# A change to a kernel

A Trainium2 kernel in raw Bass. Each change is traced through the code before it is run; then its result is given, and at the end why.

## The inputs

From the reference program:

~~~python
kernel_name = 'mk_conv_seq_d1_conv_nchw512_a3f8e4'
_drawn_inputs = setup_inputs
def setup_inputs(seed: int = 0):
    np.random.seed(seed)
    _w = jnp.asarray
    def _rec_inputs():
        import jax
        import jax.numpy as jnp
        _gk = jax.random.key(seed)
        x = -9.26e-05 + 0.9999 * jax.random.normal(jax.random.fold_in(_gk, 1), (8, 512, 96, 96), jnp.float32)
        return x
    x = _rec_inputs()
    def _L0_conv_setup():
        import jax, jax.numpy as jnp
        import numpy as np
        NEG_INF = -jnp.inf
        key = jax.random.key(seed)
        ks = jax.random.split(key, 8)
        B, C, H, W = (8, 512, 96, 96)
        IC = max(1, C // 8)
        s = 1.0 / np.sqrt(C)
        x = jax.random.normal(ks[0], (B, C, H, W), dtype=jnp.float32)
        Wq = jax.random.normal(ks[1], (IC, C), dtype=jnp.float32) * s
        bq = jax.random.normal(ks[2], (IC,), dtype=jnp.float32) * s
        Wk = jax.random.normal(ks[3], (IC, C), dtype=jnp.float32) * s
        bk = jax.random.normal(ks[4], (IC,), dtype=jnp.float32) * s
        Wv = jax.random.normal(ks[5], (C, C), dtype=jnp.float32) * s
        bv = jax.random.normal(ks[6], (C,), dtype=jnp.float32) * s
        gamma = jnp.full((1,), 0.5, dtype=jnp.float32)
        return {'x': x, 'Wq': Wq, 'bq': bq, 'Wk': Wk, 'bk': bk, 'Wv': Wv, 'bv': bv, 'gamma': gamma}
    _L0_conv_all = _L0_conv_setup()
    _L0_conv_in = {k: v for k, v in _L0_conv_all.items() if k in ('Wq', 'bq', 'Wk', 'bk', 'Wv', 'bv', 'gamma', )}
    del _L0_conv_all
    return {
        "x": x,
        "L0_conv_Wq": _L0_conv_in["Wq"],
        "L0_conv_bq": _L0_conv_in["bq"],
        "L0_conv_Wk": _L0_conv_in["Wk"],
        "L0_conv_bk": _L0_conv_in["bk"],
        "L0_conv_Wv": _L0_conv_in["Wv"],
        "L0_conv_bv": _L0_conv_in["bv"],
        "L0_conv_gamma": _L0_conv_in["gamma"],
    }
def setup_inputs(seed=0):
    import zlib
    import numpy as np
    out = dict(_drawn_inputs(seed))
    spreads = {}
    factors = {'L0_conv_bk': 8.0, 'L0_conv_bv': 2.693}
    for name, (base, spread) in spreads.items():
        noise = np.random.default_rng([zlib.crc32(name.encode()), seed]).standard_normal(out[name].shape)
        drawn = base * np.exp(spread * noise) if base else spread * noise
        out[name] = jnp.asarray(drawn.astype(out[name].dtype))
    for name, factor in factors.items():
        out[name] = (out[name] * factor).astype(out[name].dtype)
    return out
~~~

## The kernel

This version passes the check below.

~~~python
from contextlib import ExitStack
import numpy as np
import concourse.bass as bass
from concourse import mybir
F32 = mybir.dt.float32
F32R = mybir.dt.float32r
ALU = mybir.AluOpType
ACT = mybir.ActivationFunctionType
AX_X = mybir.AxisListType.X
P = 128
MASKED = -3.0e38
BANK = 512
def build_program(nc, x, wkq_t, bias_kq, wv_t, bv, gamma, ident, diag, out):
    B, C, H, W = x.shape
    values = nc.dram_tensor("values", (B, C // P, H * W, P), F32).ap()
    cross_attention(nc, x, wkq_t, bias_kq, wv_t, bv, gamma, ident, diag, values, out)
def cross_attention(nc, x, wkq_t, bias_kq, wv_t, bv_d, gamma_d, ident_d, diag_d, values, out):
    B, C, H, W = x.shape
    KT = C // P
    CT = C // P
    IC = wkq_t.shape[1] // 2
    BP = 2 * P
    NB = H * W // BP
    R = 4
    RW = R * W
    NG = H // R
    CH = 2 * R
    NCH = H // CH
    NU = H // R
    UNITS = CT * 2 * NU
    SLOTS = 6
    AHEAD = SLOTS - 1
    ROWS_Q = 4
    EXP_FIRST, EXP_LAST = 1, 7
    NORM_FIRST = 9
    PASS_FIRST = 12
    PER_CT = (NB - PASS_FIRST) // CT
    COL_BLOCKS = 2
    ROW_GAP = NU // (PER_CT - COL_BLOCKS)
    assert H == W and NB * BP == H * W and UNITS % SLOTS == 0 and PASS_FIRST + PER_CT * CT == NB
    assert 4 * RW <= 3 * R * P and CT % 2 == 0 and NCH == 12 and NG % 2 == 0
    with ExitStack() as ctx:
        def sb(name, shape, dt=F32):
            return ctx.enter_context(nc.sbuf_tensor(name, shape, dt))
        def sem(name):
            return ctx.enter_context(nc.semaphore(name))
        e_row = sb("e_row", [W, H, W])
        e_col = sb("e_col", [H, W, H])
        kq_all = sb("kq_all", [2 * IC, H, W])
        y = sb("y", [P, H, W])
        w_hi = sb("w_hi", [P, KT, C], F32R)
        w_lo = sb("w_lo", [P, KT, C], F32R)
        kq_hi = sb("kq_hi", [P, KT, 2 * IC], F32R)
        kq_lo = sb("kq_lo", [P, KT, 2 * IC], F32R)
        x_in = [sb(f"x_in{p}", [P, KT, BP]) for p in range(2)]
        x_hi = [sb(f"x_hi{p}", [P, KT, BP], F32R) for p in range(2)]
        x_lo = [sb(f"x_lo{p}", [P, KT, BP], F32R) for p in range(2)]
        v_out = [sb(f"v_out{t}", [P, C]) for t in range(2)]
        ring = sb("ring", [P, SLOTS, R, P])
        max_row = sb("max_row", [W, H])
        max_col = sb("max_col", [H, W])
        sum_row = sb("sum_row", [W, H])
        sum_col = sb("sum_col", [H, W])
        ident = sb("ident", [P, P])
        diag = sb("diag", [H, H])
        bkq = sb("bkq", [P, 1])
        bv = sb("bv", [P, CT])
        gamma = sb("gamma", [P, 1])
        gamma_bv = sb("gamma_bv", [P, CT])
        stage = ring[:, :, :, :].rearrange("p s r c -> p (s r c)")
        def k_rows(p):
            return stage[:, p * RW:(p + 1) * RW]
        def k_cols(p):
            return stage[:, (2 + p) * RW:(3 + p) * RW]
        def sum_of(b, ct):
            return kq_all if b == B - 1 and ct % 2 else y
        y_flat = y[:, :, :].rearrange("p h w -> p (h w)")
        wv_raw = y_flat[:, 0:KT * C].rearrange("p (t o) -> p t o", t=KT)
        wkq_raw = y_flat[:, KT * C:KT * (C + 2 * IC)].rearrange("p (t o) -> p t o", t=KT)
        kq_flat = kq_all[:, :, :].rearrange("c h w -> c (h w)")
        ps = ctx.enter_context(nc.psum_tensor("ps", [P, 8, BANK], F32))
        V_BANK, KQ_BANK, ROW_BANK, COL_BANK = 0, 2, 4, 6
        params_in = sem("params_in")
        wv_scaled = sem("wv_scaled")
        hi_split = sem("hi_split")
        lo_split = sem("lo_split")
        bias_scaled = sem("bias_scaled")
        x_loaded = [sem(f"x_loaded{p}") for p in range(2)]
        x_hi_done = sem("x_hi_done")
        x_lo_done = sem("x_lo_done")
        v_mm = [sem(f"v_mm{t}") for t in range(2)]
        v_kept = [sem(f"v_kept{t}") for t in range(2)]
        v_stored = [sem(f"v_stored{t}") for t in range(2)]
        kq_mm = sem("kq_mm")
        kq_kept = sem("kq_kept")
        zeros_laid = sem("zeros_laid")
        k_rows_laid = sem("k_rows_laid")
        k_cols_laid = sem("k_cols_laid")
        e_row_mm = sem("e_row_mm")
        e_col_mm = sem("e_col_mm")
        e_row_kept = sem("e_row_kept")
        e_col_kept = sem("e_col_kept")
        max_done = sem("max_done")
        stat_turned = sem("stat_turned")
        joint_done = sem("joint_done")
        shifted = sem("shifted")
        exp_done = sem("exp_done")
        sum_done = sem("sum_done")
        total_done = sem("total_done")
        inv_done = sem("inv_done")
        scaled_row = sem("scaled_row")
        scaled_col = sem("scaled_col")
        p_row_turned = [sem(f"p_row_turned{p}") for p in range(2)]
        p_col_turned = [sem(f"p_col_turned{p}") for p in range(2)]
        p_row_kept = [sem(f"p_row_kept{p}") for p in range(2)]
        p_col_kept = [sem(f"p_col_kept{p}") for p in range(2)]
        v_in = [sem(f"v_in{s}") for s in range(SLOTS)]
        att_mm = sem("att_mm")
        att_kept = sem("att_kept")
        y_loaded = sem("y_loaded")
        y2_loaded = sem("y2_loaded")
        out_stored = [sem(f"out_stored{q}") for q in range(ROWS_Q)]
        def chunk_of(e, c):
            return e[:, c * CH:(c + 1) * CH, :]
        def blocks_before(ct, rows, u):
            first = PASS_FIRST + ct * PER_CT
            if not rows:
                return [first + i for i in range(COL_BLOCKS)] if u == 0 else []
            i, rest = divmod(u, ROW_GAP)
            return [first + COL_BLOCKS + i] if rest == 0 else []
        block_ = ctx.enter_context(nc.Block())
        @block_.sync
        def _(sp):
            def load_x(n):
                b, i = divmod(n, NB)
                if b == B:
                    return
                if n >= 2:
                    sp.wait_ge(x_hi_done, n - 1)
                    sp.wait_ge(x_lo_done, n - 1)
                sp.dma_start(x_in[n % 2][:, :, :],
                             x[b].rearrange("(t p) h w -> p t (h w)", p=P)[:, :, i * BP:(i + 1) * BP]
                             ).then_inc(x_loaded[n % 2], 16)
            def store_values(n):
                b, i = divmod(n, NB)
                for t in range(2):
                    sp.wait_ge(v_kept[t], n + 1)
                    sp.dma_start(values[b].rearrange("t n c -> n t c")[i * BP + t * P:i * BP + (t + 1) * P, :, :],
                                 v_out[t][:, :].rearrange("p (t c) -> p t c", t=CT)).then_inc(v_stored[t], 16)
            def load_values(m):
                b, k = divmod(m, UNITS)
                ct, u = divmod(k, 2 * NU)
                rows, u = divmod(u, NU)
                s = m % SLOTS
                if m >= SLOTS:
                    sp.wait_ge(att_mm, m - SLOTS + 1)
                v = values[b, ct].rearrange("(h w) c -> h w c", w=W)
                if rows:
                    src = v[u * R:(u + 1) * R, :, :].rearrange("r w c -> w r c")
                else:
                    src = v[:, u * R:(u + 1) * R, :]
                sp.dma_start(ring[0:H, s, :, :], src).then_inc(v_in[s], 16)
            def load_y(b, ct, r):
                into = sum_of(b, ct)
                sp.dma_start(into[:, r * R:(r + 1) * R, :],
                             x[b, ct * P:(ct + 1) * P, r * R:(r + 1) * R, :]
                             ).then_inc(y_loaded if into is y else y2_loaded, 16)
            def store_y(b, ct, r):
                sp.wait_ge(att_kept, b * UNITS + ct * 2 * NU + NU + r + 1)
                sp.dma_start(out[b, ct * P:(ct + 1) * P, r * R:(r + 1) * R, :],
                             sum_of(b, ct)[:, r * R:(r + 1) * R, :]).then_inc(out_stored[r % ROWS_Q], 16)
            def reload_y(b, ct, r):
                sp.wait_ge(out_stored[r % ROWS_Q], (b * CT + ct) * (NU // ROWS_Q) * 16 + (r // ROWS_Q + 1) * 16)
                if b == B - 1:
                    load_y(b, ct + 2, r)
                elif ct + 1 < CT:
                    load_y(b, ct + 1, r)
                else:
                    load_y(b + 1, 0, r)
            sp.dma_start(wv_raw, wv_t.rearrange("(t p) o -> p t o", p=P)).then_inc(params_in, 16)
            sp.dma_start(wkq_raw, wkq_t.rearrange("(t p) o -> p t o", p=P)).then_inc(params_in, 16)
            sp.dma_start(gamma[:, :], gamma_d).then_inc(params_in, 16)
            sp.dma_start(bkq[:, :], bias_kq).then_inc(params_in, 16)
            sp.dma_start(bv[:, :], bv_d).then_inc(params_in, 16)
            sp.dma_start(ident[:, :], ident_d).then_inc(params_in, 16)
            sp.dma_start(diag[:, :], diag_d).then_inc(params_in, 16)
            load_x(0)
            load_x(1)
            for n in range(NB):
                load_x(n + 2)
                store_values(n)
                if n == 2:
                    sp.wait_ge(lo_split, 2)
                    for r in range(NU):
                        load_y(0, 0, r)
            for b in range(B):
                more = b + 1 < B
                next_n = (b + 1) * NB
                first = b * UNITS
                def block(i):
                    if more:
                        load_x(next_n + i + 2)
                        store_values(next_n + i)
                block(0)
                for t in range(2):
                    sp.wait_ge(v_stored[t], (b + 1) * NB * 16)
                sp.wait_ge(e_row_mm, (b + 1) * NG)
                sp.wait_ge(e_col_mm, (b + 1) * NG)
                for m in range(AHEAD):
                    load_values(first + m)
                if not more:
                    for r in range(NU):
                        load_y(b, 1, r)
                for i in range(1, PASS_FIRST):
                    block(i)
                def end_pass(ct):
                    store_y(b, ct, NU - 1)
                    if more:
                        for r in range(NU - ROWS_Q, NU):
                            reload_y(b, ct, r)
                for k in range(UNITS):
                    ct, u = divmod(k, 2 * NU)
                    rows, u = divmod(u, NU)
                    began = blocks_before(ct, rows, u) if more else []
                    for i in began:
                        load_x(next_n + i + 2)
                    if k + AHEAD < UNITS:
                        load_values(first + k + AHEAD)
                    if rows and u >= 1:
                        store_y(b, ct, u - 1)
                    if more and rows and u >= ROWS_Q:
                        reload_y(b, ct, u - ROWS_Q)
                    if not rows and u == 0 and ct:
                        end_pass(ct - 1)
                    if not more and not rows and 0 < ct < CT - 1:
                        reload_y(b, ct - 1, u)
                    for i in began:
                        store_values(next_n + i)
                end_pass(CT - 1)
            for q in range(ROWS_Q):
                sp.wait_ge(out_stored[q], B * CT * (NU // ROWS_Q) * 16)
            for t in range(2):
                sp.wait_ge(v_stored[t], B * NB * 16)
        @block_.tensor
        def _(pe):
            pe.wait_ge(params_in, 7 * 16)
            pe.wait_ge(hi_split, 2)
            pe.wait_ge(lo_split, 2)
            def block(n):
                p = n % 2
                pe.wait_ge(x_hi_done, n + 1)
                pe.wait_ge(x_lo_done, n + 1)
                for t in range(2):
                    at = slice(t * P, (t + 1) * P)
                    pe.wait_ge(v_kept[t], n)
                    i = 0
                    for k in range(KT):
                        for v, w in ((x_hi, w_hi), (x_hi, w_lo), (x_lo, w_hi)):
                            mm = nc.tensor.matmul(ps[:, V_BANK + t, 0:C], v[p][:, k, at], w[:, k, :],
                                                  start=(i == 0), stop=(i == 3 * KT - 1))
                            i += 1
                    mm.then_inc(v_mm[t], 1)
                pe.wait_ge(kq_kept, max(n - 1, 0))
                i = 0
                for k in range(KT):
                    for w, v in ((kq_hi, x_hi), (kq_hi, x_lo), (kq_lo, x_hi)):
                        mm = nc.tensor.matmul(ps[:, KQ_BANK + p, 0:BP], w[:, k, :], v[p][:, k, :],
                                              start=(i == 0), stop=(i == 3 * KT - 1))
                        i += 1
                mm.then_inc(kq_mm, 1)
            def energies(b):
                pe.wait_ge(att_kept, b * UNITS)
                pe.wait_ge(kq_kept, (b + 1) * NB)
                for g in range(NG):
                    p, at = g % 2, b * NG + g
                    pe.wait_ge(k_rows_laid, at + 1)
                    pe.wait_ge(e_row_kept, max(at - 1, 0))
                    for r in range(R):
                        mm = nc.tensor.matmul(ps[0:W, ROW_BANK + p, r * W:(r + 1) * W], kq_all[:, g * R + r, :],
                                              k_rows(p)[:, r * W:(r + 1) * W], start=True, stop=True)
                    mm.then_inc(e_row_mm, 1)
                    pe.wait_ge(k_cols_laid, at + 1)
                    pe.wait_ge(e_col_kept, max(at - 1, 0))
                    for r in range(R):
                        mm = nc.tensor.matmul(ps[0:H, COL_BANK + p, r * H:(r + 1) * H], kq_all[:, :, g * R + r],
                                              k_cols(p)[:, r * H:(r + 1) * H], start=True, stop=True)
                    mm.then_inc(e_col_mm, 1)
            def turn_stats(row, col):
                nc.tensor.transpose(ps[0:H, ROW_BANK, 0:W], row[:, :], ident[0:W, 0:W]).then_inc(stat_turned, 1)
                nc.tensor.transpose(ps[0:W, COL_BANK, 0:H], col[:, :], ident[0:H, 0:H]).then_inc(stat_turned, 1)
            def turn_probs(b, c):
                at = b * NCH + c
                pe.wait_ge(scaled_row, at + 1)
                for p in range(2):
                    pe.wait_ge(p_row_kept[p], at)
                    for r in range(R):
                        mm = nc.tensor.transpose(ps[0:W, ROW_BANK + p, r * W:(r + 1) * W],
                                                 e_row[:, c * CH + p * R + r, :], ident[0:W, 0:W])
                    mm.then_inc(p_row_turned[p], 1)
                pe.wait_ge(scaled_col, at + 1)
                for p in range(2):
                    pe.wait_ge(p_col_kept[p], at)
                    for r in range(R):
                        mm = nc.tensor.transpose(ps[0:H, COL_BANK + p, r * H:(r + 1) * H],
                                                 e_col[:, c * CH + p * R + r, :], ident[0:H, 0:H])
                    mm.then_inc(p_col_turned[p], 1)
            def attend(m, rows, u):
                s, bank = m % SLOTS, ROW_BANK + m % 4
                a = e_row if rows else e_col
                pe.wait_ge(v_in[s], (m // SLOTS + 1) * 16)
                pe.wait_ge(att_kept, max(m - 3, 0))
                for r in range(R):
                    mm = nc.tensor.matmul(ps[:, bank, r * W:(r + 1) * W], ring[0:H, s, r, :],
                                          a[:, u * R + r, :], start=True, stop=True)
                mm.then_inc(att_mm, 1)
            for n in range(NB):
                block(n)
            for b in range(B):
                def beside(i):
                    if b + 1 < B:
                        block((b + 1) * NB + i)
                energies(b)
                beside(0)
                pe.wait_ge(max_done, (b + 1) * NG * 2)
                turn_stats(max_row, max_col)
                for i in range(EXP_FIRST, EXP_LAST + 1):
                    beside(i)
                pe.wait_ge(sum_done, (b + 1) * NCH * 2)
                turn_stats(sum_row, sum_col)
                beside(EXP_LAST + 1)
                for c in range(NCH):
                    turn_probs(b, c)
                    if c % 4 == 3:
                        beside(NORM_FIRST + c // 4)
                for p in range(2):
                    pe.wait_ge(p_row_kept[p], (b + 1) * NCH)
                    pe.wait_ge(p_col_kept[p], (b + 1) * NCH)
                for k in range(UNITS):
                    ct, u = divmod(k, 2 * NU)
                    rows, u = divmod(u, NU)
                    for i in blocks_before(ct, rows, u):
                        beside(i)
                    attend(b * UNITS + k, rows, u)
        @block_.scalar
        def _(act):
            act.wait_ge(params_in, 7 * 16)
            nc.scalar.activation(kq_hi[:, :, :], wkq_raw, ACT.Copy).then_inc(hi_split, 1)
            act.wait_ge(wv_scaled, 1)
            nc.scalar.activation(w_hi[:, :, :], wv_raw, ACT.Copy).then_inc(hi_split, 1)
            def split(n):
                p = n % 2
                act.wait_ge(x_loaded[p], (n // 2 + 1) * 16)
                act.wait_ge(v_mm[1], max(n - 1, 0))
                act.wait_ge(kq_mm, max(n - 1, 0))
                nc.scalar.activation(x_hi[p][:, :, :], x_in[p][:, :, :], ACT.Copy).then_inc(x_hi_done, 1)
            def block(n):
                i = n % NB
                if n + 1 < B * NB:
                    split(n + 1)
                act.wait_ge(v_mm[0], n + 1)
                act.wait_ge(v_stored[0], n * 16)
                nc.scalar.activation(v_out[0][:, :], ps[:, V_BANK, 0:C], ACT.Copy).then_inc(v_kept[0], 1)
                act.wait_ge(kq_mm, n + 1)
                nc.scalar.activation(kq_flat[:, i * BP:(i + 1) * BP], ps[:, KQ_BANK + n % 2, 0:BP],
                                     ACT.Identity, bias=bkq[:, 0:1], scale=1.0).then_inc(kq_kept, 1)
            def lay_keys(b, g):
                p, at = g % 2, b * NG + g
                act.wait_ge(e_row_mm, max(at - 1, 0))
                nc.scalar.activation(k_rows(p)[IC:2 * IC, :],
                                     kq_flat[0:IC, g * RW:(g + 1) * RW], ACT.Copy).then_inc(k_rows_laid, 1)
                act.wait_ge(e_col_mm, max(at - 1, 0))
                nc.scalar.activation(k_cols(p)[IC:2 * IC, :].rearrange("c (r h) -> c r h", r=R),
                                     kq_all[0:IC, :, g * R:(g + 1) * R].rearrange("c h r -> c r h"),
                                     ACT.Copy).then_inc(k_cols_laid, 1)
            def energies(b):
                act.wait_ge(kq_kept, (b + 1) * NB)
                act.wait_ge(zeros_laid, b + 1)
                lay_keys(b, 0)
                act.wait_ge(att_mm, b * UNITS)
                for g in range(NG):
                    if g + 1 < NG:
                        lay_keys(b, g + 1)
                    act.wait_ge(e_row_mm, b * NG + g + 1)
                    nc.scalar.activation(e_row[:, g * R:(g + 1) * R, :].rearrange("w h v -> w (h v)"),
                                         ps[0:W, ROW_BANK + g % 2, 0:RW], ACT.Copy).then_inc(e_row_kept, 1)
            def exps(b, c):
                for j, e in enumerate((e_row, e_col)):
                    act.wait_ge(shifted, (b * NCH + c) * 2 + j + 1)
                    nc.scalar.activation(chunk_of(e, c), chunk_of(e, c), ACT.Exp).then_inc(exp_done, 1)
            def keep_rows(b, c):
                for p in range(2):
                    act.wait_ge(p_row_turned[p], b * NCH + c + 1)
                    at = c * CH + p * R
                    nc.scalar.activation(e_row[:, at:at + R, :].rearrange("v h w -> v (h w)"),
                                         ps[0:W, ROW_BANK + p, 0:RW], ACT.Copy).then_inc(p_row_kept[p], 1)
            split(0)
            for n in range(NB):
                block(n)
            for b in range(B):
                def beside(i):
                    if b + 1 < B:
                        block((b + 1) * NB + i)
                energies(b)
                beside(0)
                c = 0
                for i in range(EXP_FIRST, EXP_LAST + 1):
                    beside(i)
                    while c * (EXP_LAST - EXP_FIRST + 1) < NCH * (i - EXP_FIRST + 1):
                        exps(b, c)
                        c += 1
                beside(EXP_LAST + 1)
                for c in range(NCH):
                    keep_rows(b, c)
                    if c % 4 == 3:
                        beside(NORM_FIRST + c // 4)
                for i in range(PASS_FIRST, NB):
                    beside(i)
        @block_.vector
        def _(dve):
            dve.wait_ge(params_in, 7 * 16)
            nc.vector.tensor_scalar(wv_raw, wv_raw, gamma[:, 0:1], None, ALU.mult).then_inc(wv_scaled, 1)
            nc.vector.tensor_scalar(gamma_bv[:, :], bv[:, :], gamma[:, 0:1], None,
                                    ALU.mult).then_inc(bias_scaled, 1)
            dve.wait_ge(hi_split, 1)
            nc.vector.tensor_tensor(kq_lo[:, :, :], wkq_raw, kq_hi[:, :, :].bitcast(F32),
                                    ALU.subtract).then_inc(lo_split, 1)
            dve.wait_ge(wv_scaled, 1)
            dve.wait_ge(hi_split, 2)
            nc.vector.tensor_tensor(w_lo[:, :, :], wv_raw, w_hi[:, :, :].bitcast(F32),
                                    ALU.subtract).then_inc(lo_split, 1)
            dve.wait_ge(bias_scaled, 1)
            def split(n):
                p = n % 2
                dve.wait_ge(x_hi_done, n + 1)
                dve.wait_ge(v_mm[1], max(n - 1, 0))
                dve.wait_ge(kq_mm, max(n - 1, 0))
                nc.vector.tensor_tensor(x_lo[p][:, :, :], x_in[p][:, :, :], x_hi[p][:, :, :].bitcast(F32),
                                        ALU.subtract).then_inc(x_lo_done, 1)
            def block(n):
                if n + 1 < B * NB:
                    split(n + 1)
                dve.wait_ge(v_mm[1], n + 1)
                dve.wait_ge(v_stored[1], n * 16)
                nc.vector.tensor_copy(v_out[1][:, :], ps[:, V_BANK + 1, 0:C]).then_inc(v_kept[1], 1)
            def energies(b):
                dve.wait_ge(att_mm, b * UNITS)
                for g in range(NG):
                    at = b * NG + g
                    lines = slice(g * R, (g + 1) * R)
                    dve.wait_ge(e_col_mm, at + 1)
                    nc.vector.tensor_tensor(
                        e_col[:, lines, :], ps[0:H, COL_BANK + g % 2, 0:RW].rearrange("h (w g) -> h w g", w=R),
                        diag[:, :].unsqueeze(1).to_broadcast([H, R, H]), ALU.add).then_inc(e_col_kept, 1)
                    dve.wait_ge(e_row_kept, at + 1)
                    nc.vector.tensor_reduce(max_row[:, lines], e_row[:, lines, :], AX_X,
                                            ALU.max).then_inc(max_done, 1)
                    dve.wait_ge(e_col_kept, at + 1)
                    nc.vector.tensor_reduce(max_col[:, lines], e_col[:, lines, :], AX_X,
                                            ALU.max).then_inc(max_done, 1)
            def join_maxima(b):
                dve.wait_ge(stat_turned, b * 4 + 2)
                nc.vector.tensor_tensor(max_col[:, :], ps[0:H, ROW_BANK, 0:W], max_col[:, :],
                                        ALU.max).then_inc(joint_done, 1)
                nc.vector.tensor_tensor(max_row[:, :], ps[0:W, COL_BANK, 0:H], max_row[:, :],
                                        ALU.max).then_inc(joint_done, 1)
            def sums(b, c):
                for j, (e, total) in enumerate(((e_row, sum_row), (e_col, sum_col))):
                    dve.wait_ge(exp_done, (b * NCH + c) * 2 + j + 1)
                    nc.vector.tensor_reduce(total[:, c * CH:(c + 1) * CH], chunk_of(e, c), AX_X,
                                            ALU.add).then_inc(sum_done, 1)
            def join_sums(b):
                dve.wait_ge(stat_turned, b * 4 + 4)
                nc.vector.tensor_tensor(sum_col[:, :], ps[0:H, ROW_BANK, 0:W], sum_col[:, :],
                                        ALU.add).then_inc(total_done, 1)
                nc.vector.tensor_tensor(sum_row[:, :], ps[0:W, COL_BANK, 0:H], sum_row[:, :],
                                        ALU.add).then_inc(total_done, 1)
                dve.wait_ge(total_done, b * 2 + 2)
                nc.vector.reciprocal(sum_row[:, :], sum_row[:, :]).then_inc(inv_done, 1)
                nc.vector.reciprocal(sum_col[:, :], sum_col[:, :]).then_inc(inv_done, 1)
                dve.wait_ge(inv_done, b * 2 + 2)
            def scale_cols(c):
                nc.vector.tensor_tensor(chunk_of(e_col, c), chunk_of(e_col, c),
                                        sum_col[:, c * CH:(c + 1) * CH].unsqueeze(2).to_broadcast([H, CH, H]),
                                        ALU.mult).then_inc(scaled_col, 1)
            def keep_cols(b, c):
                for p in range(2):
                    dve.wait_ge(p_col_turned[p], b * NCH + c + 1)
                    at = c * CH + p * R
                    nc.vector.tensor_copy(e_col[:, at:at + R, :].rearrange("g w h -> g (w h)"),
                                          ps[0:H, COL_BANK + p, 0:RW]).then_inc(p_col_kept[p], 1)
            def keep_unit(b, m, ct, rows, u):
                into = sum_of(b, ct)
                got = ps[:, ROW_BANK + m % 4, 0:RW]
                dve.wait_ge(att_mm, m + 1)
                if rows:
                    part = into[:, u * R:(u + 1) * R, :].rearrange("p h w -> p (h w)")
                    nc.vector.tensor_tensor(part, got, part, ALU.add).then_inc(att_kept, 1)
                else:
                    part = into[:, :, u * R:(u + 1) * R]
                    nc.vector.scalar_tensor_tensor(part, got.rearrange("p (r h) -> p h r", r=R),
                                                   gamma_bv[:, ct:ct + 1], part, ALU.add,
                                                   ALU.add).then_inc(att_kept, 1)
            split(0)
            for n in range(NB):
                block(n)
            for b in range(B):
                def beside(i):
                    if b + 1 < B:
                        block((b + 1) * NB + i)
                energies(b)
                beside(0)
                join_maxima(b)
                c = 0
                for i in range(EXP_FIRST, EXP_LAST + 1):
                    beside(i)
                    while c * (EXP_LAST - EXP_FIRST + 1) < NCH * (i - EXP_FIRST + 1):
                        sums(b, c)
                        c += 1
                join_sums(b)
                scale_cols(0)
                beside(EXP_LAST + 1)
                for c in range(NCH):
                    if c + 1 < NCH:
                        scale_cols(c + 1)
                    keep_cols(b, c)
                    if c % 4 == 3:
                        beside(NORM_FIRST + c // 4)
                for k in range(UNITS):
                    ct, u = divmod(k, 2 * NU)
                    rows, u = divmod(u, NU)
                    for i in blocks_before(ct, rows, u):
                        beside(i)
                    if u == 0 and rows:
                        dve.wait_ge(att_kept, b * UNITS + k)
                    elif u == 0:
                        if b + 1 < B:
                            dve.wait_ge(y_loaded, (b * CT + ct + 1) * NU * 16)
                        elif ct % 2:
                            dve.wait_ge(y2_loaded, (ct // 2 + 1) * NU * 16)
                        else:
                            dve.wait_ge(y_loaded, (b * CT + ct // 2 + 1) * NU * 16)
                    keep_unit(b, b * UNITS + k, ct, rows, u)
        @block_.gpsimd
        def _(pool):
            for b in range(B):
                if b:
                    pool.wait_ge(att_mm, b * UNITS - SLOTS + 3)
                nc.gpsimd.memset(stage[0:IC, 0:4 * RW], 0.0).then_inc(zeros_laid, 1)
                pool.wait_ge(joint_done, (b + 1) * 2)
                for c in range(NCH):
                    for e, top in ((e_row, max_row), (e_col, max_col)):
                        nc.gpsimd.tensor_tensor(
                            chunk_of(e, c), chunk_of(e, c),
                            top[:, c * CH:(c + 1) * CH].unsqueeze(2).to_broadcast([H, CH, H]),
                            ALU.subtract).then_inc(shifted, 1)
                pool.wait_ge(inv_done, (b + 1) * 2)
                for c in range(NCH):
                    nc.gpsimd.tensor_tensor(
                        chunk_of(e_row, c), chunk_of(e_row, c),
                        sum_row[:, c * CH:(c + 1) * CH].unsqueeze(2).to_broadcast([W, CH, W]),
                        ALU.mult).then_inc(scaled_row, 1)
def kernel(x, L0_conv_Wq, L0_conv_bq, L0_conv_Wk, L0_conv_bk, L0_conv_Wv, L0_conv_bv, L0_conv_gamma):
    import concourse.bacc as bacc
    from concourse.bass_utils import run_bass_kernel_spmd
    x = np.ascontiguousarray(x)
    wq, wk, wv = np.asarray(L0_conv_Wq), np.asarray(L0_conv_Wk), np.asarray(L0_conv_Wv)
    side = x.shape[2]
    arrays = {
        "x": x,
        "wkq_t": np.ascontiguousarray(np.concatenate([wk, wq]).T),
        "bias_kq": np.concatenate([np.asarray(L0_conv_bk), np.asarray(L0_conv_bq)]).reshape(P, 1),
        "wv_t": np.ascontiguousarray(wv.T),
        "bv": np.ascontiguousarray(np.asarray(L0_conv_bv).reshape(-1, P).T),
        "gamma": np.ascontiguousarray(np.tile(np.asarray(L0_conv_gamma), P).reshape(P, 1)),
        "ident": np.eye(P, dtype=np.float32),
        "diag": np.where(np.eye(side, dtype=bool), np.float32(MASKED), np.float32(0)).astype(np.float32),
    }
    nc = bacc.Bacc("TRN2", target_bir_lowering=False, num_devices=1)
    args = [nc.dram_tensor(f"{n}_dram", a.shape, F32, kind="ExternalInput").ap() for n, a in arrays.items()]
    out = nc.dram_tensor("out_dram", x.shape, F32, kind="ExternalOutput").ap()
    build_program(nc, *args, out)
    r = run_bass_kernel_spmd(nc, [{f"{n}_dram": a for n, a in arrays.items()}], core_ids=[0])
    return r.results[0]["out_dram"]
~~~

## The check

Each version is built for the chip and then run in the instruction-level simulator with its race detector on. The run must end, and the outputs must be finite and agree with the reference within bounds. A version can fail by a data race, a semaphore race, a deadlock, NaN or inf, wrong values, a read of memory that it has not written, or a refusal by the build. The simulator fills memory that was never written with NaN and refuses most reads of bytes that still belong to an earlier tile.

## Change 1, to the kernel above

~~~diff
--- before.py
+++ after.py
@@ -12,9 +12,10 @@
 BANK = 512
 def build_program(nc, x, wkq_t, bias_kq, wv_t, bv, gamma, ident, diag, out):
     B, C, H, W = x.shape
+    kq_kept_out = nc.dram_tensor("keys_queries", (B, P, H * W), F32).ap()
     values = nc.dram_tensor("values", (B, C // P, H * W, P), F32).ap()
-    cross_attention(nc, x, wkq_t, bias_kq, wv_t, bv, gamma, ident, diag, values, out)
-def cross_attention(nc, x, wkq_t, bias_kq, wv_t, bv_d, gamma_d, ident_d, diag_d, values, out):
+    cross_attention(nc, x, wkq_t, bias_kq, wv_t, bv, gamma, ident, diag, kq_kept_out, values, out)
+def cross_attention(nc, x, wkq_t, bias_kq, wv_t, bv_d, gamma_d, ident_d, diag_d, keys_queries, values, out):
     B, C, H, W = x.shape
     KT = C // P
     CT = C // P
@@ -35,8 +36,8 @@
     NORM_FIRST = 9
     PASS_FIRST = 12
     PER_CT = (NB - PASS_FIRST) // CT
-    COL_BLOCKS = 2
-    ROW_GAP = NU // (PER_CT - COL_BLOCKS)
+    GAP = 2 * NU // PER_CT
+    HELD = NB - PER_CT
     assert H == W and NB * BP == H * W and UNITS % SLOTS == 0 and PASS_FIRST + PER_CT * CT == NB
     assert 4 * RW <= 3 * R * P and CT % 2 == 0 and NCH == 12 and NG % 2 == 0
     with ExitStack() as ctx:
@@ -46,8 +47,7 @@
             return ctx.enter_context(nc.semaphore(name))
         e_row = sb("e_row", [W, H, W])
         e_col = sb("e_col", [H, W, H])
-        kq_all = sb("kq_all", [2 * IC, H, W])
-        y = sb("y", [P, H, W])
+        sums_of = [sb(f"sums{p}", [P, H, W]) for p in range(2)]
         w_hi = sb("w_hi", [P, KT, C], F32R)
         w_lo = sb("w_lo", [P, KT, C], F32R)
         kq_hi = sb("kq_hi", [P, KT, 2 * IC], F32R)
@@ -55,6 +55,7 @@
         x_in = [sb(f"x_in{p}", [P, KT, BP]) for p in range(2)]
         x_hi = [sb(f"x_hi{p}", [P, KT, BP], F32R) for p in range(2)]
         x_lo = [sb(f"x_lo{p}", [P, KT, BP], F32R) for p in range(2)]
+        kq_out = sb("kq_out", [2 * IC, BP])
         v_out = [sb(f"v_out{t}", [P, C]) for t in range(2)]
         ring = sb("ring", [P, SLOTS, R, P])
         max_row = sb("max_row", [W, H])
@@ -73,11 +74,14 @@
         def k_cols(p):
             return stage[:, (2 + p) * RW:(3 + p) * RW]
         def sum_of(b, ct):
-            return kq_all if b == B - 1 and ct % 2 else y
-        y_flat = y[:, :, :].rearrange("p h w -> p (h w)")
-        wv_raw = y_flat[:, 0:KT * C].rearrange("p (t o) -> p t o", t=KT)
-        wkq_raw = y_flat[:, KT * C:KT * (C + 2 * IC)].rearrange("p (t o) -> p t o", t=KT)
-        kq_flat = kq_all[:, :, :].rearrange("c h w -> c (h w)")
+            return sums_of[(b + ct) % 2]
+        def kq_of(b):
+            return sums_of[(b + 1) % 2]
+        def flat(t):
+            return t[:, :, :].rearrange("p h w -> p (h w)")
+        raw = flat(sum_of(0, 0))
+        wv_raw = raw[:, 0:KT * C].rearrange("p (t o) -> p t o", t=KT)
+        wkq_raw = raw[:, KT * C:KT * (C + 2 * IC)].rearrange("p (t o) -> p t o", t=KT)
         ps = ctx.enter_context(nc.psum_tensor("ps", [P, 8, BANK], F32))
         V_BANK, KQ_BANK, ROW_BANK, COL_BANK = 0, 2, 4, 6
         params_in = sem("params_in")
@@ -93,6 +97,8 @@
         v_stored = [sem(f"v_stored{t}") for t in range(2)]
         kq_mm = sem("kq_mm")
         kq_kept = sem("kq_kept")
+        kq_stored = sem("kq_stored")
+        kq_loaded = sem("kq_loaded")
         zeros_laid = sem("zeros_laid")
         k_rows_laid = sem("k_rows_laid")
         k_cols_laid = sem("k_cols_laid")
@@ -117,17 +123,16 @@
         v_in = [sem(f"v_in{s}") for s in range(SLOTS)]
         att_mm = sem("att_mm")
         att_kept = sem("att_kept")
-        y_loaded = sem("y_loaded")
-        y2_loaded = sem("y2_loaded")
+        y_loaded = [sem(f"y_loaded{p}") for p in range(2)]
         out_stored = [sem(f"out_stored{q}") for q in range(ROWS_Q)]
         def chunk_of(e, c):
             return e[:, c * CH:(c + 1) * CH, :]
         def blocks_before(ct, rows, u):
-            first = PASS_FIRST + ct * PER_CT
-            if not rows:
-                return [first + i for i in range(COL_BLOCKS)] if u == 0 else []
-            i, rest = divmod(u, ROW_GAP)
-            return [first + COL_BLOCKS + i] if rest == 0 else []
+            i, rest = divmod(rows * NU + u - GAP // 2, GAP)
+            return [PASS_FIRST + ct * PER_CT + i] if rest == 0 else []
+        def held(n):
+            b, i = divmod(n, NB)
+            return max(b - 1, 0) * HELD + (min(i + 1, HELD) if b else 0)
         block_ = ctx.enter_context(nc.Block())
         @block_.sync
         def _(sp):
@@ -147,6 +152,16 @@
                     sp.wait_ge(v_kept[t], n + 1)
                     sp.dma_start(values[b].rearrange("t n c -> n t c")[i * BP + t * P:i * BP + (t + 1) * P, :, :],
                                  v_out[t][:, :].rearrange("p (t c) -> p t c", t=CT)).then_inc(v_stored[t], 16)
+            def store_kq(n):
+                b, i = divmod(n, NB)
+                if b and i < HELD:
+                    sp.wait_ge(kq_kept, n + 1)
+                    sp.dma_start(keys_queries[b, :, i * BP:(i + 1) * BP], kq_out[:, :]).then_inc(kq_stored, 16)
+            def load_kq(b):
+                for q in range(ROWS_Q):
+                    sp.wait_ge(out_stored[q], ((b - 1) * CT + CT - 1) * (NU // ROWS_Q) * 16)
+                sp.wait_ge(kq_stored, b * HELD * 16)
+                sp.dma_start(flat(kq_of(b))[:, 0:HELD * BP], keys_queries[b, :, 0:HELD * BP]).then_inc(kq_loaded, 16)
             def load_values(m):
                 b, k = divmod(m, UNITS)
                 ct, u = divmod(k, 2 * NU)
@@ -161,22 +176,15 @@
                     src = v[:, u * R:(u + 1) * R, :]
                 sp.dma_start(ring[0:H, s, :, :], src).then_inc(v_in[s], 16)
             def load_y(b, ct, r):
-                into = sum_of(b, ct)
-                sp.dma_start(into[:, r * R:(r + 1) * R, :],
+                sp.dma_start(sum_of(b, ct)[:, r * R:(r + 1) * R, :],
                              x[b, ct * P:(ct + 1) * P, r * R:(r + 1) * R, :]
-                             ).then_inc(y_loaded if into is y else y2_loaded, 16)
+                             ).then_inc(y_loaded[(b + ct) % 2], 16)
             def store_y(b, ct, r):
                 sp.wait_ge(att_kept, b * UNITS + ct * 2 * NU + NU + r + 1)
                 sp.dma_start(out[b, ct * P:(ct + 1) * P, r * R:(r + 1) * R, :],
                              sum_of(b, ct)[:, r * R:(r + 1) * R, :]).then_inc(out_stored[r % ROWS_Q], 16)
-            def reload_y(b, ct, r):
+            def landed(b, ct, r):
                 sp.wait_ge(out_stored[r % ROWS_Q], (b * CT + ct) * (NU // ROWS_Q) * 16 + (r // ROWS_Q + 1) * 16)
-                if b == B - 1:
-                    load_y(b, ct + 2, r)
-                elif ct + 1 < CT:
-                    load_y(b, ct + 1, r)
-                else:
-                    load_y(b + 1, 0, r)
             sp.dma_start(wv_raw, wv_t.rearrange("(t p) o -> p t o", p=P)).then_inc(params_in, 16)
             sp.dma_start(wkq_raw, wkq_t.rearrange("(t p) o -> p t o", p=P)).then_inc(params_in, 16)
             sp.dma_start(gamma[:, :], gamma_d).then_inc(params_in, 16)
@@ -201,23 +209,22 @@
                     if more:
                         load_x(next_n + i + 2)
                         store_values(next_n + i)
+                        store_kq(next_n + i)
                 block(0)
+                if b:
+                    for r in range(NU):
+                        landed(b - 1, CT - 1, r)
+                        load_y(b, 0, r)
                 for t in range(2):
                     sp.wait_ge(v_stored[t], (b + 1) * NB * 16)
                 sp.wait_ge(e_row_mm, (b + 1) * NG)
                 sp.wait_ge(e_col_mm, (b + 1) * NG)
                 for m in range(AHEAD):
                     load_values(first + m)
-                if not more:
-                    for r in range(NU):
-                        load_y(b, 1, r)
+                for r in range(NU):
+                    load_y(b, 1, r)
                 for i in range(1, PASS_FIRST):
                     block(i)
-                def end_pass(ct):
-                    store_y(b, ct, NU - 1)
-                    if more:
-                        for r in range(NU - ROWS_Q, NU):
-                            reload_y(b, ct, r)
                 for k in range(UNITS):
                     ct, u = divmod(k, 2 * NU)
                     rows, u = divmod(u, NU)
@@ -228,15 +235,17 @@
                         load_values(first + k + AHEAD)
                     if rows and u >= 1:
                         store_y(b, ct, u - 1)
-                    if more and rows and u >= ROWS_Q:
-                        reload_y(b, ct, u - ROWS_Q)
                     if not rows and u == 0 and ct:
-                        end_pass(ct - 1)
-                    if not more and not rows and 0 < ct < CT - 1:
-                        reload_y(b, ct - 1, u)
+                        store_y(b, ct - 1, NU - 1)
+                    if not rows and 0 < ct < CT - 1:
+                        landed(b, ct - 1, u)
+                        load_y(b, ct + 1, u)
+                    if more and not rows and ct == CT - 1 and u == GAP // 2 - 1:
+                        load_kq(b + 1)
                     for i in began:
                         store_values(next_n + i)
-                end_pass(CT - 1)
+                        store_kq(next_n + i)
+                store_y(b, CT - 1, NU - 1)
             for q in range(ROWS_Q):
                 sp.wait_ge(out_stored[q], B * CT * (NU // ROWS_Q) * 16)
             for t in range(2):
@@ -271,18 +280,21 @@
             def energies(b):
                 pe.wait_ge(att_kept, b * UNITS)
                 pe.wait_ge(kq_kept, (b + 1) * NB)
+                if b:
+                    pe.wait_ge(kq_loaded, b * 16)
+                kq = kq_of(b)
                 for g in range(NG):
                     p, at = g % 2, b * NG + g
                     pe.wait_ge(k_rows_laid, at + 1)
                     pe.wait_ge(e_row_kept, max(at - 1, 0))
                     for r in range(R):
-                        mm = nc.tensor.matmul(ps[0:W, ROW_BANK + p, r * W:(r + 1) * W], kq_all[:, g * R + r, :],
+                        mm = nc.tensor.matmul(ps[0:W, ROW_BANK + p, r * W:(r + 1) * W], kq[:, g * R + r, :],
                                               k_rows(p)[:, r * W:(r + 1) * W], start=True, stop=True)
                     mm.then_inc(e_row_mm, 1)
                     pe.wait_ge(k_cols_laid, at + 1)
                     pe.wait_ge(e_col_kept, max(at - 1, 0))
                     for r in range(R):
-                        mm = nc.tensor.matmul(ps[0:H, COL_BANK + p, r * H:(r + 1) * H], kq_all[:, :, g * R + r],
+                        mm = nc.tensor.matmul(ps[0:H, COL_BANK + p, r * H:(r + 1) * H], kq[:, :, g * R + r],
                                               k_cols(p)[:, r * H:(r + 1) * H], start=True, stop=True)
                     mm.then_inc(e_col_mm, 1)
             def turn_stats(row, col):
@@ -354,26 +366,36 @@
                 act.wait_ge(kq_mm, max(n - 1, 0))
                 nc.scalar.activation(x_hi[p][:, :, :], x_in[p][:, :, :], ACT.Copy).then_inc(x_hi_done, 1)
             def block(n):
-                i = n % NB
+                b, i = divmod(n, NB)
                 if n + 1 < B * NB:
                     split(n + 1)
                 act.wait_ge(v_mm[0], n + 1)
                 act.wait_ge(v_stored[0], n * 16)
                 nc.scalar.activation(v_out[0][:, :], ps[:, V_BANK, 0:C], ACT.Copy).then_inc(v_kept[0], 1)
                 act.wait_ge(kq_mm, n + 1)
-                nc.scalar.activation(kq_flat[:, i * BP:(i + 1) * BP], ps[:, KQ_BANK + n % 2, 0:BP],
+                if b and i < HELD:
+                    kq = kq_out[:, :]
+                    act.wait_ge(kq_stored, held(n - 1) * 16)
+                else:
+                    kq = flat(kq_of(b))[:, i * BP:(i + 1) * BP]
+                    if b and i == HELD:
+                        for q in range(ROWS_Q):
+                            act.wait_ge(out_stored[q], ((b - 1) * CT + CT - 1) * (NU // ROWS_Q) * 16)
+                nc.scalar.activation(kq, ps[:, KQ_BANK + n % 2, 0:BP],
                                      ACT.Identity, bias=bkq[:, 0:1], scale=1.0).then_inc(kq_kept, 1)
             def lay_keys(b, g):
                 p, at = g % 2, b * NG + g
                 act.wait_ge(e_row_mm, max(at - 1, 0))
                 nc.scalar.activation(k_rows(p)[IC:2 * IC, :],
-                                     kq_flat[0:IC, g * RW:(g + 1) * RW], ACT.Copy).then_inc(k_rows_laid, 1)
+                                     flat(kq_of(b))[0:IC, g * RW:(g + 1) * RW], ACT.Copy).then_inc(k_rows_laid, 1)
                 act.wait_ge(e_col_mm, max(at - 1, 0))
                 nc.scalar.activation(k_cols(p)[IC:2 * IC, :].rearrange("c (r h) -> c r h", r=R),
-                                     kq_all[0:IC, :, g * R:(g + 1) * R].rearrange("c h r -> c r h"),
+                                     kq_of(b)[0:IC, :, g * R:(g + 1) * R].rearrange("c h r -> c r h"),
                                      ACT.Copy).then_inc(k_cols_laid, 1)
             def energies(b):
                 act.wait_ge(kq_kept, (b + 1) * NB)
+                if b:
+                    act.wait_ge(kq_loaded, b * 16)
                 act.wait_ge(zeros_laid, b + 1)
                 lay_keys(b, 0)
                 act.wait_ge(att_mm, b * UNITS)
@@ -533,12 +555,7 @@
                     if u == 0 and rows:
                         dve.wait_ge(att_kept, b * UNITS + k)
                     elif u == 0:
-                        if b + 1 < B:
-                            dve.wait_ge(y_loaded, (b * CT + ct + 1) * NU * 16)
-                        elif ct % 2:
-                            dve.wait_ge(y2_loaded, (ct // 2 + 1) * NU * 16)
-                        else:
-                            dve.wait_ge(y_loaded, (b * CT + ct // 2 + 1) * NU * 16)
+                        dve.wait_ge(y_loaded[(b + ct) % 2], (b * CT // 2 + ct // 2 + 1) * NU * 16)
                     keep_unit(b, b * UNITS + k, ct, rows, u)
         @block_.gpsimd
         def _(pool):
~~~

### Trace

1. Hunks in order, with B=8, NB=36, NU=24, CT=4, UNITS=192, RW=384.
   - DRAM tensor `keys_queries` (8,128,9216) is added and passed on.
   - `COL_BLOCKS` and `ROW_GAP` are replaced by `GAP = 48//6 = 8` and `HELD = 30`.
   - `kq_all` and `y` become `sums_of[0..1]`; `kq_out` [128,256] is new.
   - `sum_of`, `kq_of`, `flat` and `raw` change the buffer mapping.
   - Semaphores `kq_stored` and `kq_loaded` are new; `y_loaded` becomes a pair.
   - `blocks_before` has a new spacing, and `held(n)` is new.
   - SP gets `store_kq`, `load_kq` and `landed`, and the order of `load_y` changes.
   - PE takes its keys from `kq_of(b)` after `kq_loaded`.
   - ACT `block` picks `kq_out` or the sums buffer, and `lay_keys` reads `kq_of(b)`.
   - The DVE wait on y is one formula.

2. Space is near the limit, so in bytes per partition: e_row, e_col and two sums 4×36864 = 147456. Adding w_hi and w_lo 16384 gives 163840; kq_hi and kq_lo 4096 gives 167936; x_in, x_hi and x_lo 24576 gives 192512. Then kq_out 1024 gives 193536, v_out 4096 gives 197632, ring 12288 gives 209920, four statistics 1536 gives 211456, ident and diag 896 gives 212352, and the small ones 40 gives 212392. The Trainium skill's SBUF page gives 224 KiB less 16 KiB of DMA scratch, about 208 KiB. About 400 bytes stay free; rounding the four tiny tensors to 32 bytes still leaves about 350. It fits narrowly.

3. Leftover names: `kq_flat`, `kq_all`, `y`, `y2_loaded`, `reload_y` and `end_pass` have every use replaced. `keep_unit` uses `sum_of(b, ct)`. The ACT `block` now defines `b` by divmod. No name dangles.

4. Block schedule: `divmod(rows * NU + u - 4, 8)` has rest 0 at positions 4, 12, 20, 28, 36, 44, with i=0..5. Position 0 gives (-1,4), so nothing. The four passes cover blocks 12..35, six each. SP, PE and DVE call the same function and ACT runs 12..35 in order. Block 29 falls at ct=2 position 44, block 30 at ct=3 position 4.

5. Start: `raw` is `sum_of(0,0)`, sums0; it uses 2560 of 9216 elements. Keys of batch 0 go to `kq_of(0)` = sums1 directly, since `b and i < HELD` is false. `load_y(0,0,r)` still waits `lo_split` 2, whose last producer follows `hi_split` 2, so all raw readers have ended.

6. Is `kq_out` overwritten during its store? ACT waits `held(n - 1) * 16`. For n=36, held(35)=0; n=37, held(36)=1; n=65 (i=29), held(64)=29; n=72, held(71)=0+30=30; n=73, held(72)=30+1=31. SP issues `store_kq` once per block with i<30, after `kq_kept` n+1. Each value is exactly the number of prior stores, and only one is in flight. The full multiple of 16 means landed, as the Trainium skill's DMA page says.

7. Does that wait close a cycle? ACT block n needs `store_kq(n-1)`, which SP runs right after `store_values(n-1)`, itself already needed by `v_stored[0]` n*16. The SP wait on `kq_kept` n+1 needs only PE's block n and the wait above. Splits for n+1 precede all of it in ACT's block. No cycle.

8. `load_kq(b+1)` runs at ct=3, column u=3. Its target for b=0 is `kq_of(1)` = sums0, which held ct=0 and ct=2. It waits each `out_stored[q]` for (0+3)*6*16 = 288. The last ct=2 store, r=23, is issued at ct=3, u=0, before this. `kq_stored` must be 30*16 = 480, and block 29's store was issued in ct=2. Both waits are satisfiable. The load covers elements 0..7679; all were written to DRAM by blocks 0..29. Each partition row is 30720 bytes, and 128 partitions give few descriptors.

9. Blocks 30..35 go straight into sums elements 7680..9215. At i==30 ACT waits the same 288 counts for all q, so ct=2 has left the buffer. Later blocks follow on the same ACT queue behind that wait. The regions of load and ACT writes are disjoint. Could ct=3 stores meet that count in place of ct=2 stores? PE's block 32, position 20 of ct=3, waits `kq_kept` n-1, which includes block 30; ct=3 row units follow it. The ACT wait is therefore past before any ct=3 store. While ACT waits, PE's block 31 has its split, issued earlier in block 30. No hang.

10. Energies for b=1: PE and ACT both wait `kq_kept` 72 and `kq_loaded` 16; for b=7, 112 after seven loads. ACT lays keys only after both, so the DMA part and its own part are complete. Zeros and ring slots are unchanged.

11. `load_y(b,1,r)` overwrites `kq_of(b)`, as (b+1)%2 is both. It comes after `e_row_mm` and `e_col_mm` reach (b+1)*24. Every matmul read is over, and ACT's key reads precede those through `k_rows_laid` and `k_cols_laid`.

12. `load_y(b,0,r)` for b≥1 writes sums[b%2], last held by ct=3 of b-1 ((b-1+3)%2 = b%2). `landed(b-1,3,r)` for b=1, r=0 waits 18*16+16 = 304, and r=23 waits 384. All 24 stores were issued by `store_y(b, CT - 1, NU - 1)` at the previous batch's end. Batch b's keys lie in the other buffer.

13. Passes: ct=1 columns wait `landed(b,0,u)` and load ct=2; ct=2 columns wait `landed(b,1,u)` and load ct=3. The last store r=23 of the former pass is issued at u=0, before `landed` begins. Are these partial waits sound when six stores share one semaphore? The DMA page warns that increments of two in-flight DMAs can mix: 16 can come partly from r=4 while r=0 is unfinished. By timing, row stores are spread over the pass as `att_kept` rises, and r=0's wait comes about 23 units after its store. On a machine with independent engines only r=20..23 have complete-count waits, so a residual doubt stays. In the starting version the last batch's `reload_y(b, ct - 1, u)` used exactly these partial counts with all 24 stores issued, and the check accepted it; the change extends that form to every batch. This remains a risk of B or C without new evidence.

14. DVE counts: for b=0, ct 0..3 wait y_loaded[0] 384, [1] 384, [0] 768, [1] 768. For b=1, ct=0 uses index 1, value 3*384 = 1152; index 1 had 768 from batch 0, plus this load. For b=7, ct=3: index 0, (14+1+1)*384 = 6144, the total of 16 loads. The next load on an index is issued only after that pass was stored, so no later load can fill a count early.

15. SP across the passes: `load_values` still runs five ahead before `store_y` blocks, and at position 4 `load_x` precedes `store_values`. DVE's ct=2 gate needs loads issued throughout ct=1 columns, and those need only ct=0 stores. No cycle. In the last batch `more` is false, so `load_kq`, blocks and key stores are absent; the final waits of 8*4*96 = 3072 match all stores.

16. New operands: ACT writes SBUF `kq_out` in fp32 from PSUM, and the DMAs join SBUF and DRAM in fp32 with partitions in dim 0. All are legal. The riskiest new access is the direct write of blocks 30..35 over the ct=2 sums; the `out_stored` wait at `i == HELD` closes it, and `load_kq` has its own. The tight space and the partial `landed` counts are the remaining doubts. The forecast is that it passes.

Verdict before the run: it passes the check (chance of passing: 86 in 100).

### Result

The version failed with a semaphore race.

~~~text
SemaphoreRace: SP (I-7775) waits for semaphore $155 out_stored1 >= 2672, which can be met by SP (I-7723) (incremented it to 2672) and also by SP (I-7735) (incremented it to 2688): on hardware the wait may pass after either.
~~~

## Trying a fix

SP's wait `out_stored1 >= 2672` is `landed(6, 3, 17)` in batch 7: 27*96 + 5*16. I-7723 stores row 17; I-7735 stores row 21 and brings the count to 2688. Nothing orders row 21's increments after row 17's, and both stores are issued before the wait. Row 17's store follows the pass's last `load_values`, so finished units do not prove that it landed, as they do for row 16. In batch 7 `block(0)` is empty and adds no waits. The change's `landed(b - 1, CT - 1, r)` therefore relies on a partial count; rows 18 and 19 have the same slip. The repair waits for each semaphore's whole pass before refilling. The `landed` calls inside the passes run beside further value loads, whose `att_mm` waits already cover the counted stores.

~~~diff
--- before.py
+++ after.py
@@ -213,6 +213,7 @@
                 block(0)
                 if b:
+                    for q in range(ROWS_Q):
+                        sp.wait_ge(out_stored[q], b * CT * (NU // ROWS_Q) * 16)
                     for r in range(NU):
-                        landed(b - 1, CT - 1, r)
                         load_y(b, 0, r)
                 for t in range(2):
~~~

For batch 7 each wait becomes 7*4*96 = 2688, the total of all stores issued so far on that semaphore. No later store exists until these waits have passed, so no uncounted increment can meet them. All 24 stores were issued before, hence no deadlock, and no space is added. A fault later in batch 7 may have been hidden, but its passes keep the `att_mm` waits that ordered the earlier batches, so the remaining risk is modest. Chance of passing: 88 in 100.

The patched version passed the check.

The run confirms that whole-pass counts before `load_y(b, 0, r)` pass the check; the patched version was not run on a chip. That the `att_mm` waits cover the passes' `landed` calls is supported by their passing unchanged, not tested alone. The patch cures the fault. It gives up refilling the early rows while the last stores are still landing, also in batches 1 to 6, where the check had raised nothing.

## Why change 1 failed

A wait for at least a count is safe from an increment that it did not count when that increment is ordered after the wait, or after the increments that the wait counted. The DMA page of the Trainium skill adds that two DMAs in flight on one semaphore mix their per-engine increments. A chip could be harmed where load and store packets run on different engines: `load_y(7, 0, 17)` may then overwrite rows of `sums_of[1]` that store 17 still reads (not run). Before the change, `reload_y` ran three rows behind `store_y` in all batches but the last, so its wait came before the next store on its semaphore.

The trace in hindsight. Step 13 named the hazard and the DMA page's warning, then weighed it on timing: "r=0's wait comes about 23 units after its store", and on the check having accepted the same counts. That gap holds for every row only in the column units of ct=1 and ct=2.

Step 12 visited the failing place, `landed(b - 1, CT - 1, r)`, worked out the counts for r=0 and r=23, and took "All 24 stores were issued" as enough. Issue is not completion, and it lets a later store's increments help to meet a partial count.

In the starting kernel, `if more and rows and u >= ROWS_Q` reloaded r = u-4 before store r+4 was issued, and `end_pass` waited only for r=20..23, the full totals. Its last batch did use partial counts, but over column units whose `load_values` calls wait on `att_mm`. Those waits show that value loads issued after the counted store had landed. Asking what plays that part for r=17 at the start of batch 7 would have shown that nothing does. The patched version waits for full totals there.

To carry over. When a change moves waits on a semaphore shared by several DMAs, list for each wait every increment already issued and not yet waited for. A partial count among them identifies no single transfer, unless the uncounted increments are ordered after the counted ones or something else already proves that the counted transfers have landed; distance in the program proves nothing by itself.
